# A change to a kernel

A Trainium2 kernel in raw Bass. Each change is traced through the code before it is run; then its result is given, and at the end why.

## The inputs

From the reference program:

~~~python
kernel_name = 'mk_gnn_preln_d4_gnn_r16_73e607'
~~~

The reference program's inputs, by name, type and shape:

~~~text
x: float32 [625, 512]
src: int32 [10625]
dst: int32 [10625]
edge_attr_64: float32 [10625, 64]
edge_type_2: int32 [10625]
L0_gnn_basis1: float32 [30, 512, 512]
L0_gnn_att1: float32 [2, 30]
L0_gnn_gate_w1: float32 [2, 512, 1]
L0_gnn_root1: float32 [512, 512]
L0_gnn_bias1: float32 [512]
L0_gnn_basis2: float32 [30, 512, 512]
L0_gnn_att2: float32 [2, 30]
L0_gnn_gate_w2: float32 [2, 512, 1]
L0_gnn_root2: float32 [512, 512]
L0_gnn_bias2: float32 [512]
L1_gnn_W_gcn: float32 [512, 512]
L1_gnn_b_gcn: float32 [512]
L1_gnn_W_dense: float32 [512, 512]
L1_gnn_b_dense: float32 [512]
L2_gnn_W1: float32 [1088, 512]
L2_gnn_b1: float32 [512]
L2_gnn_W2: float32 [512, 512]
L2_gnn_b2: float32 [512]
L2_gnn_W3: float32 [1024, 512]
L2_gnn_b3: float32 [512]
L2_gnn_W4: float32 [512, 512]
L2_gnn_b4: float32 [512]
L2_gnn_gamma: float32 [512]
L2_gnn_beta: float32 [512]
L3_gnn_W: float32 [512, 1024]
L3_gnn_b: float32 [512]
~~~

## The kernel

This version passes the check below. Parts that the changes do not touch are left out, as marked.

~~~python
import itertools
from contextlib import ExitStack
import numpy as np
import concourse.bass as bass
from concourse import mybir
F32 = mybir.dt.float32
F32R = mybir.dt.float32r
BF16 = mybir.dt.bfloat16
FP16 = mybir.dt.float16
I32 = mybir.dt.int32
ALU = mybir.AluOpType
ACT = mybir.ActivationFunctionType
AX_X = mybir.AxisListType.X
P = 128
N = 625
E = 10625
D = 512
ED = 64
NB = 30
NT = -(-N // P)
NP = NT * P
KT = D // P
ET = -(-E // P)
HALF = NP // 2
SUB = 28
# ... lines 26 to 28 left out
CLAMP = 1e9
NG = NT + 1
NS = ET + NT - 2
# ... lines 32 to 38 stand in the diff
def gnn_stack(nc, a, out):
    ctx = ExitStack()
    with ctx:
        def sb(name, shape, dt, where=ctx):
            return where.enter_context(nc.sbuf_tensor(name, shape, dt))
        TURN = (2, 3)
        sems = {}
        def sem(name):
            if name not in sems:
                sems[name] = nc.alloc_semaphore(name)
            return sems[name]
# ... lines 50 to 52 left out
            nc.all_engine_barrier()
        def above_zero(v):
            return not isinstance(v, int) or v > 0
# ... lines 56 to 62 stand in the diff
        PS = ctx.enter_context(nc.psum_tensor("PS", [P, 8, 512], F32))
        x_rows = sb("x_rows", [P, NT, D], F32)
        h_rows = sb("h_rows", [P, NT, D], F32)
        hT = sb("hT", [P, KT, NP], F32)
        ident = sb("ident", [P, P], F32)
        slot_of_col = sb("slot_of_col", [P, P], F32)
        chunk_of = sb("chunk_of", [1, 2, SC], I32)
# ... lines 70 to 74 left out
        def newton_rsqrt(dve, name, n, v, r0, tmp, r):
            nc.vector.tensor_tensor(tmp, r0, r0, ALU.mult).then_inc(sem(name), 1)
            dve.wait_ge(sem(name), n + 1)
            nc.vector.tensor_tensor(r, tmp, v, ALU.mult).then_inc(sem(name), 1)
            dve.wait_ge(sem(name), n + 2)
            nc.vector.tensor_scalar(tmp, r, -0.5, 1.5, ALU.mult, ALU.add).then_inc(sem(name), 1)
            dve.wait_ge(sem(name), n + 3)
            nc.vector.tensor_tensor(r, r0, tmp, ALU.mult).then_inc(sem(name), 1)
# ... lines 83 to 86 left out
        def norm_stats_dve(dve, q, src, ready=None):
            for c in range(NT):
                if ready:
                    dve.wait_ge(sem(ready), c + 1)
                nc.vector.bn_stats(stats[:, c, :], src[:, c, :]).then_inc(sem("norm_bn"), 1)
            for c in range(NT):
                dve.wait_ge(sem("norm_bn"), 2 * NT * q + c + 1)
                nc.vector.bn_aggr(moments[:, c, :], stats[:, c, :]).then_inc(sem("norm_bn"), 1)
            dve.wait_ge(sem("norm_bn"), 2 * NT * (q + 1))
            nc.vector.tensor_scalar(var_eps, moments[:, :, 1], EPS, None, ALU.add).then_inc(sem("norm_var"), 1)
        def norm_act(act, q):
            act.wait_ge(sem("norm_var"), q + 1)
            nc.scalar.activation(ln_var, var_eps, ACT.Ln).then_inc(sem("norm_ln"), 1)
            act.wait_ge(sem("norm_ln"), q + 1)
            nc.scalar.activation(rs0, ln_var, ACT.Exp, scale=-0.5).then_inc(sem("norm_est"), 1)
        def norm_rows_dve(dve, q, src, dst, relu=None):
            dve.wait_ge(sem("norm_est"), q + 1)
            newton_rsqrt(dve, "norm_newton", 4 * q, var_eps, rs0, rtmp, rstd)
            for c in range(NT):
                nc.vector.tensor_scalar(dst[:, c, :], src[:, c, :], moments[:, c, 0:1], rstd[:, c:c + 1],
                                        ALU.subtract, ALU.mult).then_inc(sem("norm_rows"), 1)
            if relu:
                for c in range(NT):
                    dve.wait_ge(sem("norm_rows"), NT * q + c + 1)
                    nc.vector.tensor_scalar(dst[:, c, :], dst[:, c, :], 0.0, None, ALU.max).then_inc(sem(relu), 1)
# ... lines 112 to 124 left out
        def rows_pe(pe, tag, terms, banks):
            for c in range(NT):
                if above_zero(c + 1 - len(banks)):
                    pe.wait_ge(sem(tag + "_ev"), c + 1 - len(banks))
                for n, (l, r) in enumerate(terms):
# ... lines 130 to 132 left out
        rec5_src = sb("rec5_src", [P, ET, 2], F32)
        slot_row = sb("slot_row", [P, 2, ET], I32)
        counts_rec = sb("counts_rec", [P, 2 * NT * NP], F32)
# ... lines 136 to 142 stand in the diff
            w_rel = [sb(f"w_rel{l}", [P, 2, KT, D], F32, early) for l in range(2)]
            ring1 = sb("ring1", [P, RING1, 4 * D], F32, early)
            ring2 = sb("ring2", [P, RING2, LOW * D], F32, early)
            y_more = sb("y_more", [P, 2, D], F32, early)
            stage = sb("stage", [P, STAGE, D], F32, early)
            root = sb("root", [P, KT, D], F32, early)
# ... lines 149 to 156 stand in the diff
            ends = sb("ends", [P, 2, ET], F32, early)
            kind = sb("kind", [P, ET], F32, early)
            att_col = [sb(f"att_col{l}", [QROWS, 2], F32, early) for l in range(2)]
            quarter = sb("quarter", [QROWS, 4], F32, early)
            mixer = [sb(f"mixer{l}", [QROWS, 32], F32, early) for l in range(2)]
            att2 = sb("att2", [P, 2 * NB], F32, early)
            gate_cols = sb("gate_cols", [P, KT, 4], F32, early)
            bgcn_col = sb("bgcn_col", [P, KT], F32, early)
            rec3_src = sb("rec3_src", [P, SUB, REC], F32, early)
            place = sb("place", [P, 2, ET], F32, early)
# ... lines 167 to 169 left out
            earlier = sb("earlier", [P, P], BF16, early)
            earlier_tile = sb("earlier_tile", [P, ET + 1], BF16, early)
            one_col = sb("one_col", [P, 1], BF16, early)
            sort_space = w_rel[1][:].rearrange("p r k o -> p (r k o)")
            sort_at = list(itertools.accumulate([0, NG * P, NG * ET, NG * (ET + 1), 2 * ET, 2 * ET, 2 * ET, 2 * SC, 2 * NG, 2 * NG, 2 * NG, NG, 2 * ET, 4 * SC, SC // 8, D // 2]))
# ... lines 175 to 178 left out
            group, slot, slot_tile = (part(j).rearrange("p (d t) -> p d t", d=2) for j in (3, 4, 5))
            chunk_f = part(6).rearrange("p (d t) -> p d t", d=2)
            tiles_of, first_tile, first_slot = (part(j).rearrange("p (d k) -> p d k", d=2) for j in (7, 8, 9))
            group_id = part(10)
            values = part(11).rearrange("p (j t) -> p j t", j=2)
            by_chunk = part(12).rearrange("p (j t) -> p j t", j=4)
# ... lines 185 to 191 stand in the diff
            def y(r, c):
                n = 2 * c + r
                return y_more[:, n, :] if n < 2 else ring1[:, 3 - (n - 2) // 4, (n - 2) % 4 * D:((n - 2) % 4 + 1) * D]
            bias1, bias2, bdense_row, b1_row = (rows_in[:, j, :] for j in range(4))
            deg, ln_deg, dinv0, dtmp, dinv = (small2[:, j, :] for j in range(5))
            SIDE, SORT_BANK, MOVE_BANK = 7, 5, 6
# ... lines 198 to 220 stand in the diff
            def _(pe):
                def solo(name):
                    if side:
                        pe.wait_ge(sem("side_ev"), len(side))
                    side[name] = len(side)
                    return SIDE
                def turn(name, alone):
                    n = len(side)
                    pe.wait_ge(sem("side_ev"), max(n - 2, alone))
# ... lines 230 to 237 stand in the diff
                        pe.wait_ge(sem("packing"), NT * g)
                        pe.wait_ge(sem("packed"), NT * g)
# ... lines 240 to 251 stand in the diff
                                     start=False, stop=False, skip_group_check=True).then_inc(sem("hot_used"), 1)
                def tile_sums():
                    pe.wait_ge(sem("in_group"), 3)
# ... lines 255 to 266 left out
                def mix(n, bank):
                    pe.wait_ge(sem(f"basis_in{slot_of[n]}"), 16 * times[n] + 16)
                    for c in range(4):
                        m = nc.tensor.matmul(PS[32 * c:32 * c + 32, bank, :], mixer[n // COLS1][:], ring1[0:QROWS, slot_of[n], c * D:(c + 1) * D],
                                             start=True, stop=True)
                    m.then_inc(sem("side_mm"), 1)
# ... lines 273 to 311 left out
                for e in range(ET):
# ... lines 313 to 316 left out
                    if e in T0_AT:
# ... lines 318 to 320 left out
                        turn_rows(c, solo(("T0", c)))
                    if e == G0_AT:
                        pe.wait_ge(sem("gate_in"), 16)
                        gates(0, range(NT), solo("G0"))
                    if e in R0_SORT:
                        c = R0_SORT.index(e)
                        pe.wait_ge(sem("root_in"), 16)
                        product(c, root, solo(("R0", c))).then_inc(sem("side_mm"), 1)
                pe.wait_ge(sem("words"), 1)
                for t in range(NS):
# ... lines 331 to 335 left out
                    if t in MIX_COUNT:
                        n = SORT_MIXED + MIX_COUNT.index(t)
                        mix(n, solo(piece(n)))
                    if t in R0_COUNT:
                        c = len(R0_SORT) + R0_COUNT.index(t)
                        product(c, root, solo(("R0", c))).then_inc(sem("side_mm"), 1)
                alone = len(side) + 2
                pe.wait_ge(sem("w_rel1_in"), 16)
                for n, (r, c) in enumerate(Y0):
                    if n == 2:
                        pe.wait_ge(sem("packed"), 3 * NT)
                    product(c, w_rel[0][:, r, :, :], solo(("Y0", r, c)) if n < 2 else turn(("Y0", r, c), alone)).then_inc(sem("side_mm"), 1)
                    for m in LATE_MIX.get(n, ()):
                        if n == 1:
                            pe.wait_ge(sem("packed"), 3 * NT)
                        mix(m, turn(piece(m), alone))
                for c in range(NT):
                    pe.wait_ge(sem("packing"), 2 * NT + c + 1)
                pe.wait_ge(sem("side_ev"), side["Y0", 1, NT - 1] + 1)
                for c in range(NT):
                    gathered(c, 0)
                    if c:
                        pe.wait_ge(sem("h1"), c)
                        turn_rows(c - 1, turn(("T1", c - 1), alone))
                for c in range(NT):
                    if c == 1:
                        pe.wait_ge(sem("h1"), NT)
                        turn_rows(NT - 1, turn(("T1", NT - 1), alone))
                    pe.wait_ge(sem("side_ev"), side["T1", c] + 1)
                    gates(1, (c,), turn(("G1", c), alone))
                    if c == 0:
                        pe.wait_ge(sem("w_rel2_in"), 32)
                        pe.wait_ge(sem("summed2"), 2 * NB)
                    for r in range(2):
                        product(c, w_rel[1][:, r, :, :], turn(("Y1", r, c), alone)).then_inc(sem("side_mm"), 1)
# ... lines 371 to 373 left out
                pe.wait_ge(sem("side_ev"), side["Y1", 1, NT - 1] + 1)
# ... lines 375 to 399 left out
                pe.wait_ge(sem("side_ev"), side["both", KT - 1] + 1)
                for c in range(NT):
                    pe.wait_ge(sem("side_ev"), side["T2", c] + 1)
                    product(c, w_both, turn(("YL", c), alone)).then_inc(sem("side_mm"), 1)
                pe.wait_ge(sem("adj"), NT)
                for c in range(NT):
                    pe.wait_ge(sem("x1"), c + 1)
                    for s in range(NT):
                        if c == 0:
                            pe.wait_ge(sem("side_ev"), side["YL", s] + 1)
# ... lines 410 to 415 left out
                for c in range(NT):
                    pe.wait_ge(sem("side_ev"), side["T3", c] + 1)
                    product(c, w_ij[0], turn(("tab0", c), alone)).then_inc(sem("side_mm"), 1)
# ... lines 419 to 424 left out
            def _(sp):
                w_of = lambda name: a[name].rearrange("(k p) o -> p k o", p=P)
                def load(n):
                    if last_in[n] is not None:
                        sp.wait_ge(sem("side_mm"), side[piece(last_in[n])] + 1)
                    src = a["basis1_rows"][n] if n < COLS1 else a["basis2_rows"][n - COLS1]
                    sp.dma_start(ring1[0:QROWS, slot_of[n], :], src).then_inc(sem(f"basis_in{slot_of[n]}"), 16)
                def store(n):
                    scratch, cols, j = (w1_dram, COLS1, n) if n < COLS1 else (w2_dram, COLS2, n - COLS1)
                    sp.wait_ge(sem("side_ev"), side[piece(n + 1)] + 1)
                    for c in range(4):
                        sp.dma_start(scratch[:, cols * c + j:cols * c + j + 2, :],
                                     stage[32 * c:32 * c + 8, n % STAGE:n % STAGE + 2, :]).then_inc(sem(f"w_out{n // 2 % (STAGE // 2)}"), 16)
                def load_low(b):
                    if b >= RING2:
                        sp.wait_ge(sem("summed2"), 2 * (b - RING2) + 2)
                    else:
                        sp.wait_ge(sem("pad_out"), 48)
                    sp.dma_start(ring2[:, b % RING2, :], a["basis2_low"][b]).then_inc(sem(f"low_in{b % RING2}"), 16)
                sp.dma_start(idx[:], a["edge_ends"]).then_inc(sem("idx_in"), 16)
                sp.dma_start(node_of_col[:], a["in_node_of_col"].broadcast_to((P, NP))).then_inc(sem("cols_in"), 16)
# ... lines 446 to 450 left out
                sp.dma_start(slot_of_col[:], a["in_slot_of_col"].broadcast_to((P, P))).then_inc(sem("slots_in"), 16)
# ... lines 452 to 454 left out
                sp.dma_start(x_rows[:, 0:NT - 1, :], a["in_x"][0:(NT - 1) * P, :]
                             .rearrange("(c p) f -> p c f", p=P)).then_inc(sem("x_in"), 16)
                sp.wait_ge(sem("x_zero"), 1)
                sp.dma_start(x_rows[0:N - (NT - 1) * P, NT - 1, :], a["in_x"][(NT - 1) * P:N, :]).then_inc(sem("x_in"), 16)
# ... lines 459 to 462 left out
                for n in range(RING1, COLS1 + COLS2):
                    load(n)
                    if n == W1_BEFORE:
                        for h in range(STAGE // 2):
                            sp.wait_ge(sem(f"w_out{h}"), 64 * pairs_of(h, COLS1))
                        sp.dma_start(w_rel[0][:].rearrange("p r k o -> p (r k) o"),
                                     w1_dram.rearrange("q p o -> p q o")).then_inc(sem("w_rel1_in"), 16)
                    if n % 2:
                        store(n - 5)
                    if n == 6:
# ... lines 473 to 491 stand in the diff
                sp.dma_start(root[:], w_of("L0_gnn_root2")).then_inc(sem("root_in"), 16)
                sp.wait_ge(sem("side_mm"), side["Y0", 1, NT - 1] + 1)
# ... lines 494 to 496 left out
                sp.wait_ge(sem("summed2"), 2 * NB)
                sp.dma_start(w_gcnT, a["w_gcnT"].rearrange("(k p) o -> p k o", p=P)).then_inc(sem("dense_in"), 16)
                sp.dma_start(w_dense, w_of("L1_gnn_W_dense")).then_inc(sem("dense_in"), 16)
# ... lines 500 to 503 left out
                for c in range(NT):
                    sp.wait_ge(sem("side_ev"), side["tab0", c] + 1)
# ... lines 506 to 510 left out
            def _(pool):
# ... lines 512 to 517 left out
                nc.gpsimd.memset(x_rows[:, NT - 1, :], 0.0).then_inc(sem("x_zero"), 1)
                nc.gpsimd.memset(blank, 0.0).then_inc(sem("blank"), 1)
                pool.wait_ge(sem("blank"), 1)
                for h in range(2):
# ... lines 522 to 532 stand in the diff
                    if p < 2:
                        pool.wait_ge(sem("sorted1"), 16 * SUB * (p + 1))
                        pool.dma_start(rec3_src[:], a["edge_rec"][:, part_of(p + 1), :]).then_inc(sem(f"rec3_in{p + 1}"), 16)
# ... lines 536 to 538 left out
            def _(dve):
                def move_hots(e):
                    if e >= HOT:
# ... lines 542 to 562 stand in the diff
                                            ALU.is_equal).then_inc(sem("one_hot"), 1)
                    nc.vector.tensor_scalar(is_src[:, t % HOT, :], node_of_col[:], by_chunk[:, 2, t:t + 1], by_chunk[:, 3, t:t + 1],
                                            ALU.is_equal, ALU.mult).then_inc(sem("one_hot"), 1)
                def groups():
# ... lines 567 to 571 left out
                    nc.vector.tensor_scalar(group, ends[:], 1.0 / P, -255.0 / 512, ALU.mult, ALU.add).then_inc(sem("group"), 1)
                    dve.wait_ge(sem("group"), 1)
                    nc.vector.tensor_scalar(group, group, ROUND, -ROUND, ALU.add, ALU.add).then_inc(sem("group"), 1)
                    dve.wait_ge(sem("group"), 2)
                    dve.wait_ge(sem("group_id"), 1)
                    dve.wait_ge(sem("in_group"), 1)
                    for d in range(2):
                        nc.vector.tensor_tensor(in_group[:, d, :, 0:ET], group[:, d, :].unsqueeze(1).broadcast_to((P, NG, ET)),
# ... lines 580 to 586 stand in the diff
                def records():
                    nc.vector.tensor_copy(rec5_src[:, :, 0].bitcast(I32), idx[:, :, 1]).then_inc(sem("rec_set"), 1)
                    nc.vector.tensor_scalar(rec5_src[:, :, 1], place[:, 0, :], 1.0, None, ALU.add).then_inc(sem("rec_set"), 1)
                    dve.wait_ge(sem("rec3_in0"), 16)
                    nc.vector.tensor_scalar(rec3_src[:, :, 2], place[:, 1, part_of(0)], 1.0, None, ALU.add).then_inc(sem("rec_set"), 1)
                def pack_chunks():
                    digit = chunk_f[:, 1, :].rearrange("p (j i) -> p j i", i=8)
                    dve.wait_ge(sem("chunk_f"), 4)
                    for i in range(7, -1, -1):
                        if i == 7:
                            nc.vector.tensor_copy(words_f, digit[:, :, i]).then_inc(sem("word_step"), 1)
                        else:
# ... lines 599 to 607 stand in the diff
                                          PS[0:ET, SORT_BANK, 0:2 * NG].unsqueeze(2).broadcast_to((ET, 2 * NG, P))).then_inc(sem("per_tile"), 1)
                    dve.wait_ge(sem("first_tile"), 1)
                    nc.vector.memset(first_tile[:, :, NG - 1], float(NS)).then_inc(sem("first_tile"), 1)
                def slots(d):
                    n, k, v = tiles_of[:, d, :], slot[:, d, :], slot_tile[:, d, :]
                    rank = PS[:, SORT_BANK, 0:NG * (ET + 1)].rearrange("p (k t) -> p k t", k=NG)
                    dve.wait_ge(sem("ranked"), 2 - d)
                    step = sem(f"slot_step{d}")
                    nc.vector.tensor_scalar(n, rank[:, :, ET], 1.0 / P, (P - 1) / P - 255.0 / 512, ALU.mult, ALU.add).then_inc(step, 1)
                    dve.wait_ge(step, 1)
                    nc.vector.tensor_scalar(n, n, ROUND, -ROUND, ALU.add, ALU.add).then_inc(step, 1)
                    dve.wait_ge(step, 2)
                    for j in range(1, NT):
                        nc.vector.tensor_tensor(first_tile[:, d, j:j + 1], first_tile[:, d, j - 1:j], tiles_of[:, d, j - 1:j],
                                                ALU.add).then_inc(step, 1)
                        dve.wait_ge(step, 2 + j)
                    dve.wait_ge(sem("first_tile"), 2)
                    nc.vector.tensor_scalar(first_slot[:, d, :], first_tile[:, d, :], float(P), None, ALU.mult).then_inc(step, 1)
                    dve.wait_ge(step, 7)
                    nc.vector.tensor_tensor(ranks, rank[:, :, 0:ET], first_slot[:, d, :].unsqueeze(2).broadcast_to((P, NG, ET)),
                                            ALU.add).then_inc(sem("rank_read"), 1)
                    dve.wait_ge(sem("rank_read"), 2 - d)
                    nc.vector.tensor_tensor(ranks, ranks, in_group[:, d, :, 0:ET], ALU.mult).then_inc(step, 1)
                    dve.wait_ge(step, 8)
                    nc.vector.tensor_reduce(k, ranks.rearrange("p k t -> p t k"), AX_X, ALU.add).then_inc(step, 1)
                    dve.wait_ge(step, 9)
                    nc.vector.tensor_scalar(v, k, 1.0 / P, -255.0 / 512, ALU.mult, ALU.add).then_inc(step, 1)
                    dve.wait_ge(step, 10)
                    nc.vector.tensor_scalar(v, v, ROUND, -ROUND, ALU.add, ALU.add).then_inc(step, 1)
                    dve.wait_ge(step, 11)
                    nc.vector.scalar_tensor_tensor(k, v, -float(P), k, ALU.mult, ALU.add).then_inc(step, 1)
                    dve.wait_ge(step, 12)
                    nc.vector.scalar_tensor_tensor(ranks[:, 0, :], k, float(SC), v, ALU.mult, ALU.add).then_inc(step, 1)
                    dve.wait_ge(step, 13)
                    nc.vector.tensor_copy(slot_row[:, d, :], ranks[:, 0, :]).then_inc(sem(f"slot_row{d}"), 1)
                def chunks(d):
                    f = chunk_f[:, d, :]
                    for j in range(1, NT):
                        if j == 1:
                            nc.vector.tensor_scalar(f, slot_of_col[:, 0:SC], first_tile[:, d, j:j + 1], None, ALU.is_gt).then_inc(sem("chunk_f"), 1)
                        else:
                            dve.wait_ge(sem("chunk_f"), 4 * (1 - d) + j - 1)
                            nc.vector.scalar_tensor_tensor(f, slot_of_col[:, 0:SC], first_tile[:, d, j:j + 1], f,
                                                           ALU.is_gt, ALU.add).then_inc(sem("chunk_f"), 1)
                    dve.wait_ge(sem("chunk_f"), 4 * (2 - d))
                    nc.vector.tensor_copy(chunk_of[0:1, d, :], f[0:1, :]).then_inc(sem("chunk_of"), 1)
                def unpack(g, c):
# ... lines 655 to 659 left out
                    nc.vector.tensor_scalar(w, v, 1.0 / PACK, -(PART * P / 2) / PACK, ALU.mult, ALU.add).then_inc(sem("ones_part"), 1)
# ... lines 661 to 663 left out
                    if g == 0:
                        nc.vector.scalar_tensor_tensor(counts[0][:, c, :], w, -PACK, v, ALU.mult, ALU.add).then_inc(sem("counts"), 1)
                    else:
                        dve.wait_ge(sem("counts"), n - NT + 1)
                        nc.vector.tensor_tensor(counts[1][:, c, :], counts[1][:, c, :], w, ALU.add).then_inc(sem("ones_read"), 1)
                        nc.vector.scalar_tensor_tensor(v, w, -PACK, v, ALU.mult, ALU.add).then_inc(sem("ones_read"), 1)
                        dve.wait_ge(sem("ones_read"), 2 * (n - NT) + 2)
                        nc.vector.tensor_tensor(counts[0][:, c, :], counts[0][:, c, :], v, ALU.add).then_inc(sem("counts"), 1)
                def sum2(n):
                    b, r = n // 2, n % 2
                    dve.wait_ge(sem(f"low_in{b % RING2}"), 16 * (b // RING2) + 16)
                    w = w_rel[1][:, r, 0:LOW, :].rearrange("p k o -> p (k o)")
                    scale = att2[:, r * NB + b:r * NB + b + 1]
                    if b == 0:
                        nc.vector.tensor_scalar(w, ring2[:, b % RING2, :], scale, None, ALU.mult).then_inc(sem("summed2"), 1)
                    else:
                        dve.wait_ge(sem("summed2"), n - 1)
                        nc.vector.scalar_tensor_tensor(w, ring2[:, b % RING2, :], scale, w, ALU.mult, ALU.add).then_inc(sem("summed2"), 1)
                def gate(name, n, cols):
                    dve.wait_ge(sem("side_ev"), side[name] + 1)
# ... lines 684 to 686 left out
                def norm_chunk(q, c):
                    s = NT * q + c
                    nc.vector.bn_stats(stats[:, c, :], x_rows[:, c, :]).then_inc(sem("chunk_bn"), 1)
# ... lines 690 to 695 left out
                    nc.vector.tensor_scalar(h_rows[:, c, :], x_rows[:, c, :], moments[:, c, 0:1], rstd[:, c:c + 1],
                                            ALU.subtract, ALU.mult).then_inc(sem("chunk_rows"), 1)
                dve.wait_ge(sem("idx_in"), 16)
                nc.vector.tensor_copy(ends[:, 0, :], idx[:, :, 0]).then_inc(sem("keys"), 1)
                nc.vector.tensor_copy(ends[:, 1, :], idx[:, :, 1]).then_inc(sem("keys"), 1)
                dve.wait_ge(sem("type_in"), 16)
                nc.vector.tensor_copy(kind[:], etype).then_inc(sem("keys"), 1)
                dve.wait_ge(sem("keys"), 3)
                nc.vector.tensor_scalar(kind[:], kind[:], 0.0, None, ALU.not_equal).then_inc(sem("keys"), 1)
# ... lines 705 to 710 left out
                for l in range(2):
                    for r in range(2):
                        nc.vector.tensor_scalar(mixer[l][:, 4 * r:4 * r + 4], quarter[:], att_col[l][:, r:r + 1], None,
                                                ALU.mult).then_inc(sem("mixer"), 1)
                nc.vector.memset(two[:], 2.0).then_inc(sem("two"), 1)
                nc.vector.memset(none, 0.0).then_inc(sem("zeros"), 1)
# ... lines 717 to 735 stand in the diff
                    for c in range(NT):
                        if t == PART + 5 + 2 * c:
# ... lines 738 to 747 stand in the diff
                for c in range(NT):
                    dve.wait_ge(sem("side_ev"), side["R0", c] + 1)
                    nc.vector.tensor_tensor(h_rows[:, c, :], h_rows[:, c, :], bias1, ALU.add).then_inc(sem("r0_bias"), 1)
                done = 0
                for c in range(NT):
                    for n in range(done, done + SUM2_BEFORE_H1[c]):
                        sum2(n)
                    done += SUM2_BEFORE_H1[c]
                    dve.wait_ge(sem("r0_bias"), c + 1)
                    dve.wait_ge(sem("o0_mm"), c + 1)
# ... lines 758 to 764 stand in the diff
                        for m in range(NT):
                            nc.vector.tensor_tensor(x_rows[:, m, :], x_rows[:, m, :], bias2, ALU.add).then_inc(sem("xb"), 1)
                nc.vector.tensor_tensor(all_edges[:], counts[0], counts[1], ALU.add).then_inc(sem("all_edges"), 1)
# ... lines 768 to 770 left out
                dve.wait_ge(sem("w_rel2_in"), 32)
                for k in range(KT):
                    nc.vector.tensor_scalar(bgcn_rep[:, k, :], slot_of_col[:], 0.0, bgcn_col[:, k:k + 1], ALU.mult,
# ... lines 774 to 778 left out
                for c in range(NT):
                    dve.wait_ge(sem("o1_mm"), c + 1)
                    dve.wait_ge(sem("xb"), c + 1)
                    nc.vector.tensor_tensor(x_rows[:, c, :], x_rows[:, c, :], PS[:, c, :], ALU.add).then_inc(sem("x1"), 1)
                    dve.wait_ge(sem("x1"), c + 1)
                    norm_chunk(0, c)
                for s in range(NT):
                    dve.wait_ge(sem("side_ev"), side["adj", (NT + 1) * s // 4] + 1)
                    own = adj[:, s, s * P:(s + 1) * P]
                    nc.vector.tensor_tensor(own, own, ident[:], ALU.add).then_inc(sem("adj"), 1)
                dve.wait_ge(sem("side_ev"), side["shift"] + 1)
                nc.vector.tensor_tensor(shift_row, shift_row, bdense_row, ALU.add).then_inc(sem("shift"), 1)
                dve.wait_ge(sem("shift"), 1)
                for c in range(NT):
                    dve.wait_ge(sem("chunk_rows"), c + 1)
                    nc.vector.tensor_tensor(x_rows[:, c, :], x_rows[:, c, :], shift_row, ALU.add).then_inc(sem("xs"), 1)
                for c in range(NT):
                    dve.wait_ge(sem("xs"), c + 1)
                    dve.wait_ge(sem("oL_mm"), c + 1)
                    if c == 0:
                        dve.wait_ge(sem("side_mm"), side["T2", NT - 1] + 1)
                    nc.vector.scalar_tensor_tensor(x_rows[:, c, :], PS[:, c, :], dinv[:, c:c + 1], x_rows[:, c, :],
                                                   ALU.mult, ALU.add).then_inc(sem("x2"), 1)
# ... lines 802 to 806 left out
                for c in range(NT):
                    dve.wait_ge(sem("side_mm"), side["T3", c] + 1)
                    nc.vector.tensor_scalar(h_rows[:, c, :], h_rows[:, c, :], 0.0, None, ALU.max).then_inc(sem("h3"), 1)
            @block.scalar
            def _(act):
                alone = side["Y0", 1, 0] + 1
# ... lines 813 to 816 left out
                def keep_stage(name, s):
                    bank = turned(name)
                    if s >= STAGE:
                        act.wait_ge(sem(f"w_out{s // 2 % (STAGE // 2)}"), 64 * (s // STAGE))
                    nc.scalar.copy(stage[:, s % STAGE, :], PS[:, bank, :]).then_inc(sem("side_ev"), 1)
                def pack(g):
                    act.wait_ge(sem("hot_used"), ET + PART * (g + 1))
# ... lines 824 to 828 left out
                    for c in range(NT):
                        bank, at = TAIL_OF(c)
                        nc.scalar.copy(packed[:, c, 512:NP], PS[:, bank, at:at + TAIL]).then_inc(sem("packed"), 1)
# ... lines 832 to 848 left out
                    nc.scalar.activation(ln_var[:, c:c + 1], var_eps[:, c:c + 1], ACT.Ln).then_inc(sem("chunk_ln"), 1)
                    act.wait_ge(sem("chunk_ln"), s + 1)
                    nc.scalar.activation(rs0[:, c:c + 1], ln_var[:, c:c + 1], ACT.Exp, scale=-0.5).then_inc(sem("chunk_est"), 1)
                act.preload_act_table_set("natural_log_exp_and_others")
                for n in range(MIX_FIRST):
                    keep_stage(piece(n), n)
                norm_act(act, 0)
                for e in range(ET):
                    if e in MIX_SORT:
                        n = MIX_FIRST + MIX_SORT.index(e)
                        keep_stage(piece(n), n)
                    if e in T0_AT:
                        c = T0_AT.index(e)
                        keep_turned(("T0", c), c, True)
                    if e == G0_AT:
                        gate_exp("G0", slice(0, 2 * NT))
                    if e in R0_SORT:
                        c = R0_SORT.index(e)
                        keep_product(("R0", c), h_rows[:, c, :])
                for t in range(NS):
                    if t % PART == PART - 1:
                        pack(t // PART)
                    if t in MIX_COUNT:
                        n = SORT_MIXED + MIX_COUNT.index(t)
                        keep_stage(piece(n), n)
                    if t in R0_COUNT:
                        c = len(R0_SORT) + R0_COUNT.index(t)
                        keep_product(("R0", c), h_rows[:, c, :])
                act.wait_ge(sem("gate"), 1)
                for n, (r, c) in enumerate(Y0):
# ... lines 879 to 931 left out
        with p3:
# ... lines 933 to 955 left out
            def _(sp):
# ... lines 957 to 966 left out
                sp.dma_start(rows_in2[:], a["in_rows_in2"].broadcast_to((P, 4 * D)).rearrange("p (r o) -> p r o", r=4)).then_inc(sem("rows2_in"), 16)
# ... lines 968 to 1008 left out
            def _(dve):
# ... lines 1010 to 1031 left out
                def one_hot(t):
# ... lines 1033 to 1171 left out
        with p45:
# ... lines 1173 to 1218 left out
            def _(dve):
# ... lines 1220 to 1272 left out
                def one_hot(t):
# ... lines 1274 to 1380 left out
            def _(pe):
# ... lines 1382 to 1422 left out
                def turn(j):
                    pe.wait_ge(sem("is_src5"), TURN_GROUP * (j + 1))
                    if j:
                        pe.wait_ge(sem("is_srcT"), j)
                    for g in range(TURN_GROUP):
                        m = nc.tensor.transpose(PS[:, TURN_BANK, g * P:(g + 1) * P], is_src5[:, (TURN_GROUP * j + g) % HOT5, :], ident[:])
                    m.then_inc(sem("turned"), 1)
# ... lines 1430 to 1477 left out
                chunks = {}
# ... lines 1479 to 1493 left out
def lay_out(inputs):
    g = {n: np.asarray(v) for n, v in inputs.items()}
    f32 = np.float32
    ends = np.full((ET * P, 2), NP, np.int32)
    ends[:E, 0], ends[:E, 1] = g["src"], g["dst"]
    kind = np.zeros((ET * P,), np.int32)
# ... lines 1500 to 1546 left out
~~~

## The check

Each version is built for the chip and then run in the instruction-level simulator with its race detector on. The run must end, and the outputs must be finite and agree with the reference within bounds. A version can fail by a data race, a semaphore race, a deadlock, NaN or inf, wrong values, a read of memory that it has not written, or a refusal by the build. The simulator fills memory that was never written with NaN and refuses most reads of bytes that still belong to an earlier tile. The race detector takes semaphore waits and drains, with what follows from them, as order. Queue order serves between TensorE's matmuls and transposes, except in the row-tile case below; on another engine it does not order a compute instruction's write after an earlier compute instruction's read, whatever the distance. It also counts as data races, when nothing orders them, two engines on one PSUM bank and 32-partition quadrant, reads included; two matmuls from different row tiles of one tiling mode into one bank and quadrant; and two Pool instructions in which different Q7 cores both read or both write the same 16 partitions, the cores being counted from each operand's start partition. A wait on an engine's compute instruction covers its earlier compute instructions. Most reads of SBUF or PSUM bytes last written under another tensor's name are refused, padding included.

## Change 1, to the kernel above

~~~diff
--- before.py
+++ after.py
@@ -32,7 +32,8 @@
 SC = NS + 1
 REC = 4 + ED
 ROUND = 12582912.0
-LOW = 2
+KIND = 1024.0
+LOW = 1
 PART = NS // 3
 assert ET == 3 * SUB and NS == 3 * PART and PART * P < PACK and (PACK + 1) * PART * P < 2**24 and NB * 4 <= QROWS
 TAIL = NP - 512
@@ -56,7 +57,7 @@
         def dram(name, shape, dt=F32):
             return nc.dram_tensor(name, shape, dt, kind="Internal").ap()
         w1_dram = dram("w1_scratch", (8, P, D))
-        w2_dram = dram("w2_scratch", (8, P // 2, D))
+        w2_dram = dram("w2_scratch", (8, (KT - LOW) * P // 4, D))
         tables = [[dram(f"table_{l}_{s}", (NP, D)) for s in "ij"] for l in (2, 3)]
         rec3_dram = dram("rec3_scratch", (P * SC, REC))
         rec5_dram = dram("rec5_scratch", (P * SC, 2))
@@ -136,7 +137,7 @@
         rec = counts_rec[:, 0:SC * REC].rearrange("p (t w) -> p t w", t=SC)
         early = ctx.enter_context(ExitStack())
         with early:
-            RING1, RING2, COLS1, COLS2, STAGE, HOT = 4, 4, 32, 16, 6, 6
+            RING1, RING2, COLS1, COLS2, STAGE, HOT = 4, 8, 32, 24, 6, 6
             part_of = lambda p: slice(SUB * p, SUB * (p + 1))
             pairs_of = lambda h, cols: len(range(h, cols // 2, STAGE // 2))
             counts = [counts_rec[:, NT * NP * r:NT * NP * (r + 1)].rearrange("p (c n) -> p c n", c=NT) for r in range(2)]
@@ -149,8 +150,8 @@
             rows_in = sb("rows_in", [P, 4, D], F32, early)
             packed = sb("packed", [P, NT, NP], F32, early)
             ones_part = sb("ones_part", [P, NP], F32, early)
-            is_slot = sb("is_slot", [P, HOT, P], BF16, early)
-            is_src = sb("is_src", [P, HOT, NP], BF16, early)
+            is_slot = sb("is_slot", [P, HOT, P], FP16, early)
+            is_src = sb("is_src", [P, HOT, NP], FP16, early)
             words = sb("words", [1, SC // 8], I32, early)
             node_of_col = sb("node_of_col", [P, NP], FP16, early)
             idx = sb("idx", [P, ET, 2], I32, early)
@@ -185,7 +186,7 @@
             words_f, none = part(13), part(14).bitcast(BF16)
             blank = ring2[:].rearrange("p b o -> p (b o)")[:, 0:SC // 2 * REC]
             adj = ring1[:, 0:2, :].rearrange("p b o -> p (b o)")[:, 0:NT * NP].rearrange("p (c n) -> p c n", c=NT)
-            w_gcnT, w_dense = (ring2[:, 2 * j:2 * j + 2, :].rearrange("p b (k o) -> p (b k) o", o=D) for j in range(2))
+            w_gcnT, w_dense = (ring2[:, 4 * j:4 * j + 4, :] for j in range(2))
             all_edges = packed
             w_both = packed[:].rearrange("p c n -> p (c n)")[:, 0:KT * D].rearrange("p (k o) -> p k o", k=KT)
             w_ij = [w_rel[0][:, r, :, :] for r in range(2)]
@@ -198,23 +199,21 @@
             TAIL_OF = lambda c: (5, c * TAIL) if c < 4 else (6, 0)
             tails = PS[:, 5:7, :].rearrange("p b (u o) -> p (b u) o", o=TAIL)
             NCOLS = COLS1 + COLS2
-            MIX_FIRST, MIX_SORT, MIX_COUNT = 6, range(2, ET, 7), range(1, NS, 4)
+            MIX_FIRST, MIX_SORT, MIX_COUNT = 6, range(2, ET, 6), tuple(t - (t == 57) for t in range(1, NS, 4))
             SORT_MIXED = MIX_FIRST + len(MIX_SORT)
             COUNT_MIXED = SORT_MIXED + len(MIX_COUNT)
-            T0_AT, G0_AT, R0_SORT, R0_COUNT = range(12, 37, 6), 44, (52, 66), (18, 40, 62)
-            FREE_AFTER = COUNT_MIXED + 1
-            slot_of = [n % RING1 if n < FREE_AFTER else (n - FREE_AFTER + 1) % 3 for n in range(NCOLS)]
+            T0_AT, G0_AT, R0_SORT, R0_COUNT = range(36, 61, 6), 66, (73, 82), (10, 28, 57)
+            Y0 = [(r, c) for c in range(NT) for r in range(2)]
+            LATE = (1, 1, 2, 2, 2, 2, 1, 1, 1, 1)
+            late_at = [COUNT_MIXED + sum(LATE[:n]) for n in range(len(Y0) + 1)]
+            LATE_MIX = {n: range(late_at[n], late_at[n + 1]) for n in range(len(Y0))}
+            slot_of = [n % 4 if n < late_at[2] else (n - late_at[2]) % 3 if n < late_at[6] else (n - late_at[6]) % 2 for n in range(NCOLS)]
             times = [slot_of[:n].count(slot_of[n]) for n in range(NCOLS)]
             last_in = [max((m for m in range(n) if slot_of[m] == slot_of[n]), default=None) for n in range(NCOLS)]
-            LATE_MIX = {1: (COUNT_MIXED,), 2: (COUNT_MIXED + 1,), 3: (COUNT_MIXED + 2,), 4: (COUNT_MIXED + 3,),
-                        5: (COUNT_MIXED + 4, COUNT_MIXED + 5), 6: (COUNT_MIXED + 6,), 7: (COUNT_MIXED + 7,)}
-            W1_BEFORE = 37
-            Y0 = [(r, c) for c in range(NT) for r in range(2)]
+            W1_BEFORE, LOW_FROM = 37, 40
             piece = lambda n: ("mix1", n) if n < COLS1 else ("mix2", n - COLS1)
-            SUM2_BEFORE_H1 = (38, 6, 6, 6, 4)
-            assert COUNT_MIXED + 8 == NCOLS and COLS1 < W1_BEFORE and sum(SUM2_BEFORE_H1) <= 2 * NB
-            assert max(n for n in range(NCOLS) if slot_of[n] == 3) < COUNT_MIXED
-            assert max(n for n in range(NCOLS) if slot_of[n] == 2) <= COUNT_MIXED + 5
+            SUM2_BEFORE_H1 = (16, 11, 11, 11, 11)
+            assert late_at[-1] == NCOLS and COLS1 < W1_BEFORE and sum(SUM2_BEFORE_H1) <= 2 * NB
             side = {}
             block = early.enter_context(nc.Block())
             @block.tensor
@@ -230,8 +229,8 @@
                     side[name] = n
                     return 5 + n % 3
                 def sort(e):
-                    pe.wait_ge(sem("one_hot"), 4 * e + 4)
-                    nc.tensor.matmul(PS[:, MOVE_BANK, 0:3 * SC], is_slot[:, e % HOT, :], is_src[:, e % HOT, 0:3 * SC],
+                    pe.wait_ge(sem("one_hot"), 3 * e + 3)
+                    nc.tensor.matmul(PS[:, MOVE_BANK, 0:2 * SC], is_slot[:, e % HOT, :], is_src[:, e % HOT, 0:2 * SC],
                                      start=(e == 0), stop=(e == ET - 1), skip_group_check=True).then_inc(sem("hot_used"), 1)
                 def clear(g):
                     if g:
@@ -240,12 +239,12 @@
                     else:
                         pe.wait_ge(sem("zeros"), 1)
                         pe.wait_ge(sem("rank_read"), 2)
-                        pe.wait_ge(sem("by_chunk"), 5)
+                        pe.wait_ge(sem("by_chunk"), 4)
                     for bank in range(7):
                         nc.tensor.matmul(PS[:, bank, 0:512 if bank < 6 else TAIL], none[:, 0:P], none[:, 0:512 if bank < 6 else TAIL],
                                          start=True, stop=False, skip_group_check=True)
                 def count(t, c):
-                    pe.wait_ge(sem("one_hot"), 4 * ET + 2 * t + 2)
+                    pe.wait_ge(sem("one_hot"), 3 * ET + 2 * t + 2)
                     nc.tensor.matmul(PS[:, bass.ds(c, 1), :].rearrange("p c o -> p (c o)"), is_slot[:, t % HOT, :], is_src[:, t % HOT, 0:512],
                                      start=False, stop=False, skip_group_check=True)
                     nc.tensor.matmul(tails[:, bass.ds(c, 1), :].rearrange("p c o -> p (c o)"), is_slot[:, t % HOT, :], is_src[:, t % HOT, 512:NP],
@@ -473,19 +472,20 @@
                         sp.dma_start(rec3_src[:], a["edge_rec"][:, part_of(0), :]).then_inc(sem("rec3_in0"), 16)
                     if n == 9:
                         sp.dma_start(root[:], w_of("L0_gnn_root1")).then_inc(sem("root_in"), 16)
+                    if 0 <= n - LOW_FROM < RING2:
+                        load_low(n - LOW_FROM)
                     if n == 20:
+                        sp.dma_start(rows_in[:], a["in_rows_in"].broadcast_to((P, 4 * D)).rearrange("p (r o) -> p r o", r=4)).then_inc(sem("rows_in"), 16)
                         sp.dma_start(att2[:], a["att2_row"].broadcast_to((P, 2 * NB))).then_inc(sem("att2_in"), 16)
                         sp.dma_start(bgcn_col[:], a["in_bgcn_col"]).then_inc(sem("bgcn_in"), 16)
                 for n in (COLS1 + COLS2 - 4, COLS1 + COLS2 - 2):
                     store(n)
-                sp.dma_start(rows_in[:], a["in_rows_in"].broadcast_to((P, 4 * D)).rearrange("p (r o) -> p r o", r=4)).then_inc(sem("rows_in"), 16)
-                for b in range(RING2):
-                    load_low(b)
                 for h in range(STAGE // 2):
                     sp.wait_ge(sem(f"w_out{h}"), 64 * pairs_of(h, COLS1 + COLS2))
                 sp.wait_ge(sem("chunk_of"), 2)
+                sp.wait_ge(sem("hot_used"), ET + NS)
                 for r in range(2):
-                    sp.dma_start(w_rel[1][:, r, LOW:KT, :], w2_dram[4 * r:4 * r + 4].rearrange("(k h) c o -> (h c) k o", h=2)).then_inc(sem("w_rel2_in"), 16)
+                    sp.dma_start(w_rel[1][:, r, LOW:KT, :], w2_dram[4 * r:4 * r + 4].rearrange("q c o -> (q c) o").rearrange("(k p) o -> p k o", p=P)).then_inc(sem("w_rel2_in"), 16)
                 for b in range(RING2, NB):
                     load_low(b)
                 sp.wait_ge(sem("side_mm"), side["R0", NT - 1] + 1)
@@ -522,11 +522,15 @@
                     pool.dma_start(rec3_dram.rearrange("(p t) w -> p (t w)", p=P)[:, h * SC // 2 * REC:(h + 1) * SC // 2 * REC],
                                    blank).then_inc(sem("pad_out"), 16)
                 pool.dma_start(rec5_dram.rearrange("(p t) w -> p (t w)", p=P), blank[:, 0:2 * SC]).then_inc(sem("pad_out"), 16)
+                def slots_of_part(p):
+                    pool.wait_ge(sem(f"rec3_in{p}"), 16)
+                    nc.gpsimd.tensor_scalar(rec3_src[:, :, 2], place[:, 1, part_of(p)], 1.0, None, ALU.add).then_inc(sem("rec_set"), 1)
                 pool.wait_ge(sem("pad_out"), 48)
                 pool.wait_ge(sem("rec_set"), 3)
                 pool.wait_ge(sem("slot_row1"), 1)
                 for p in range(3):
                     if p:
+                        slots_of_part(p)
                         pool.wait_ge(sem("rec_set"), 3 + p)
                     for t in range(SUB):
                         scatter(SUB * p + t, rec3_src[:, t, :])
@@ -542,21 +546,19 @@
                         dve.wait_ge(sem("hot_used"), e - HOT + 1)
                     nc.vector.tensor_scalar(is_slot[:, e % HOT, :], node_of_col[:, 0:P], slot[:, 1, e:e + 1], None,
                                             ALU.is_equal).then_inc(sem("one_hot"), 1)
-                    for j, value in enumerate((values[:, 0, :], values[:, 1, :], place[:, 0, :])):
+                    for j, value in enumerate((values[:, 0, :], values[:, 1, :])):
                         nc.vector.tensor_scalar(is_src[:, e % HOT, SC * j:SC * (j + 1)], node_of_col[:, 0:SC], slot_tile[:, 1, e:e + 1],
                                                 value[:, e:e + 1], ALU.is_equal, ALU.mult).then_inc(sem("one_hot"), 1)
                 def read_moved():
-                    moved = PS[:, MOVE_BANK, 0:3 * SC].rearrange("p (j t) -> p j t", j=3)
+                    moved = PS[:, MOVE_BANK, 0:2 * SC].rearrange("p (j t) -> p j t", j=2)
                     dst_s, kind_s, src_s, weight_s = (by_chunk[:, j, :] for j in range(4))
                     dve.wait_ge(sem("hot_used"), ET)
+                    nc.vector.tensor_scalar(kind_s, moved[:, 1, :], KIND, None, ALU.is_ge).then_inc(sem("by_chunk"), 1)
                     nc.vector.tensor_scalar(dst_s, moved[:, 0, :], -1.0, None, ALU.add).then_inc(sem("by_chunk"), 1)
-                    nc.vector.tensor_scalar(kind_s, moved[:, 1, :], 8.0, None, ALU.is_ge).then_inc(sem("by_chunk"), 1)
                     dve.wait_ge(sem("by_chunk"), 2)
-                    nc.vector.scalar_tensor_tensor(src_s, kind_s, -8.0, moved[:, 1, :], ALU.mult, ALU.add).then_inc(sem("by_chunk"), 1)
+                    nc.vector.scalar_tensor_tensor(src_s, kind_s, -KIND, moved[:, 1, :], ALU.mult, ALU.add).then_inc(sem("by_chunk"), 1)
                     nc.vector.tensor_scalar(weight_s, kind_s, PACK - 1.0, 1.0, ALU.mult, ALU.add).then_inc(sem("by_chunk"), 1)
-                    dve.wait_ge(sem("by_chunk"), 3)
-                    nc.vector.scalar_tensor_tensor(src_s, src_s, float(P), moved[:, 2, :], ALU.mult, ALU.add).then_inc(sem("by_chunk"), 1)
-                    dve.wait_ge(sem("by_chunk"), 5)
+                    dve.wait_ge(sem("by_chunk"), 4)
                 def count_hots(t):
                     dve.wait_ge(sem("hot_used"), ET + t - HOT + 1)
                     nc.vector.tensor_scalar(is_slot[:, t % HOT, :], node_of_col[:, 0:P], by_chunk[:, 0, t:t + 1], None,
@@ -580,7 +582,7 @@
                                                 group_id.unsqueeze(2).broadcast_to((P, NG, ET)), ALU.is_equal).then_inc(sem("in_group"), 1)
                 def places():
                     nc.vector.scalar_tensor_tensor(place[:], group, -float(P), ends[:], ALU.mult, ALU.add).then_inc(sem("place"), 1)
-                    nc.vector.scalar_tensor_tensor(values[:, 1, :], kind[:], 8.0, group[:, 0, :], ALU.mult, ALU.add).then_inc(sem("place"), 1)
+                    nc.vector.scalar_tensor_tensor(values[:, 1, :], kind[:], KIND, ends[:, 0, :], ALU.mult, ALU.add).then_inc(sem("place"), 1)
                     dve.wait_ge(sem("place"), 2)
                     nc.vector.tensor_scalar(values[:, 0, :], place[:, 1, :], 1.0, None, ALU.add).then_inc(sem("values"), 1)
                     dve.wait_ge(sem("values"), 1)
@@ -599,9 +601,6 @@
                             nc.vector.scalar_tensor_tensor(words_f, words_f, 8.0, digit[:, :, i], ALU.mult, ALU.add).then_inc(sem("word_step"), 1)
                         dve.wait_ge(sem("word_step"), 8 - i)
                     nc.vector.tensor_copy(words[:], words_f[0:1, :]).then_inc(sem("words"), 1)
-                def later_records(p):
-                    dve.wait_ge(sem(f"rec3_in{p}"), 16)
-                    nc.vector.tensor_scalar(rec3_src[:, :, 2], place[:, 1, part_of(p)], 1.0, None, ALU.add).then_inc(sem("rec_set"), 1)
                 def tile_counts():
                     dve.wait_ge(sem("tile_sums"), 1)
                     nc.vector.tensor_copy(per_tile[0:ET].rearrange("t d k p -> t (d k) p"),
@@ -717,19 +716,25 @@
                 tile_counts()
                 places()
                 slots(1)
-                dve.wait_ge(sem("x_in"), 32)
-                norm_stats_dve(dve, 0, x_rows)
-                chunks(1)
-                pack_chunks()
-                slots(0)
-                norm_rows_dve(dve, 0, x_rows, h_rows)
                 dve.wait_ge(sem("cols_in"), 16)
                 for e in range(ET):
                     move_hots(e)
-                    if e == 60:
+                    if e == 20:
+                        dve.wait_ge(sem("x_in"), 32)
+                        norm_stats_dve(dve, 0, x_rows)
+                    if e == 26:
+                        norm_rows_dve(dve, 0, x_rows, h_rows)
+                    if e == 40:
+                        slots(0)
+                    if e == 50:
+                        chunks(1)
+                    if e == 56:
+                        pack_chunks()
+                    if e == 64:
+                        records()
+                    if e == 76:
                         gate("G0", 1, slice(0, 2 * NT))
-                    if e == 66:
-                        records()
+                        chunks(0)
                 read_moved()
                 for t in range(NS):
                     count_hots(t)
@@ -738,10 +743,8 @@
                             unpack(0, c)
                         if t == 2 * PART + 5 + 2 * c:
                             unpack(1, c)
-                chunks(0)
                 for c in range(NT):
                     unpack(2, c)
-                later_records(1)
                 dve.wait_ge(sem("att2_in"), 16)
                 dve.wait_ge(sem("chunk_of"), 2)
                 dve.wait_ge(sem("rows_in"), 16)
@@ -758,7 +761,6 @@
                     nc.vector.tensor_tensor(h_rows[:, c, :], h_rows[:, c, :], PS[:, c, :], ALU.add).then_inc(sem("h1"), 1)
                 for n in range(done, 2 * NB):
                     sum2(n)
-                later_records(2)
                 for c in range(NT):
                     gate(("G1", c), c + 2, slice(2 * c, 2 * c + 2))
                     if c == 0:
~~~

### Trace

Step 1. The hunks in order.
- `LOW` goes 2→1 and `KIND` = 1024.0 appears.
- `w2_dram` becomes (8, 96, 512).
- `RING2` goes 4→8 and `COLS2` 16→24.
- `is_slot` and `is_src` go BF16→FP16.
- `w_gcnT` and `w_dense` become plain slices of `ring2`.
- The schedule tables `MIX_SORT`, `MIX_COUNT`, `T0_AT`, `G0_AT`, `R0_*`, `LATE_MIX` and `slot_of` are redrawn.
- `sort` moves two columns of values, so its `one_hot` count is 3 per tile. `clear` and `count` follow it.
- SP: `rows_in` and eight `load_low` calls move into the load loop, a `hot_used` wait appears, and the `w_rel2` load is respelled.
- Pool takes over the slots of record parts 1 and 2.
- DVE: `move_hots`, `read_moved` and `places` change. `norm_stats_dve`, `norm_rows_dve`, `slots(0)`, `chunks`, `pack_chunks` and `records` move into the tile loop, and `later_records` goes.

Step 2. Sizes. NT=5, ET=84, NS=87, SC=88, NG=6, PART=29, KT=4. `ring2` was 4×1024 words per partition and is now 8×512, the same. `blank` needs 44×68 = 2992 words of those 4096. `w_gcnT` is [P,4,512] with o=512, as the load of (k p) o with k=4 expects. `is_slot` and `is_src` keep two bytes per element. Space is unchanged.

Step 3. Do the tables close? `range(2, 84, 6)` has 14 members, so `SORT_MIXED` = 20. `range(1, 87, 4)` has 22 members, 57 becoming 56, so `COUNT_MIXED` = 42. `sum(LATE)` = 14 and 42+14 = 56 = 32+24, so the assert holds. 16+44 = 60 = 2·NB. The builder's asserts pass.

Step 4. Is FP16 exact here? `values[:, 1, :]` is at most 1024+640 = 1664, below 2048, so every integer is held. `read_moved` splits at 1024, and `ends` never reaches that alone. The matmul's two operands are both FP16, and the clear's two are both BF16. The definition of `PACK` is left out; the printed assert forces it above 3712 and below about 4519, and whether it is an exact FP16 value cannot be read off.

Step 5. The overlay of `sort_space` on `w_rel[1]`: `by_chunk` lies at words 2672–3024 and `none` at 3035–3291. The `w_rel2` load writes 512–2047 and 2560–4095, so both now lie under the DMA. Can it land while they are read? SP has `sp.wait_ge(sem("hot_used"), ET + NS)`. That count needs every `count`, each of which waited for `one_hot` from `count_hots`, so the DVE reads are behind it, and so are the clears that precede those matmuls on TensorE. That line closes the question. `sum2` with r=1 writes 2048–2559 (`slot_tile`, `chunk_f`, `first_tile` and others, parts of `slot` and `values` among them); DVE waits for `chunk_of` ≥ 2 and has waited for `hot_used` ≥ 84 in `read_moved`, which cover those reads.

Step 6. DRAM order of `w2_dram`. The old form read row h·64+c of (k h), which is flat row (q, c). The new form is `"q c o -> (q c) o"` then `"(k p) o -> p k o"`: the same flat order, 4×96 = 384 = 3×128. `store` reaches row 24·3+23 = 95, in bounds. How `lay_out` cuts `basis2_rows` and `basis2_low` is left out.

Step 7. Now the moved norm. Before, DVE issued `norm_stats_dve(dve, 0, x_rows)` ahead of the tile loop. Now it is under `if e == 20:`, after `move_hots(20)`. Who waits for it? ACT's unchanged code runs `for n in range(MIX_FIRST): keep_stage(piece(n), n)`, then `norm_act(act, 0)`, then its tile loop with `keep_stage` for `MIX_SORT`. `norm_act` opens with `act.wait_ge(sem("norm_var"), q + 1)`, that is ≥ 1. The increment is the last line of `norm_stats_dve`. So ACT stops with six stage pieces evacuated, `side_ev` = 6, until DVE passes e=20.

Step 8. Can PE feed DVE as far as e=20 with `side_ev` held at 6? `move_hots(e)` waits `hot_used` ≥ e−HOT+1 = e−5 for e ≥ 6. At e=20 that is 15, so PE must have finished sorts 0 to 14.

PE's loop body lines 313–316 are left out, but the `MIX_COUNT` branch is printed as `mix(n, solo(piece(n)))`, and ACT's loop evacuates piece 6 at e=2, piece 7 at e=8, piece 8 at e=14. `solo` waits `side_ev` ≥ `len(side)`. `turn` needs `alone`, which is assigned only after both loops, and it rotates over banks 5 to 7, while bank 6 is `MOVE_BANK` here; `solo` is the form available.

By hand:
- e=2: `len(side)` = 6, `side_ev` = 6, passes; piece 6 goes to bank 7.
- e=3 to 7: sorts proceed as `one_hot` arrives.
- e=8: piece 7 waits `side_ev` ≥ 7. The seventh increment is ACT's `keep_stage(piece(6), 6)`, which stands after `norm_act(act, 0)`. PE stops with `hot_used` = 9 at most (8 if the sort follows the mix).

Step 9. DVE then: `move_hots(13)` needs 8, `move_hots(14)` needs 9 and may pass, `move_hots(15)` needs 10 and does not. e=20 is never reached. The cycle is DVE `hot_used` → PE `side_ev` → ACT `norm_var` → DVE. Does anything else raise these? The printed `side_ev` increments for stage pieces are ACT copies; `hot_used` comes only from PE's `sort` and `count`; `norm_var` comes only from `norm_stats_dve`. The old code escaped because the stats stood before `move_hots(0)`. With the new `MIX_SORT` step of 6, the second mix still falls at e=8, well before 20.

Step 10. Remaining places, briefly. `chunk_f` counts 1–4 then 5–8 in the order chunks(1), chunks(0): consistent. `rec_set` takes 3 from DVE before Pool adds 4 and 5, after Pool's own wait for 3: ordered. `clear(0)` waits `by_chunk` ≥ 4, matching four increments. In `load_low`, `pad_out` ≥ 48 orders the ring against `blank`.

Step 11. Weighing. Nothing found makes the build refuse the kernel, and no race was found earlier in the run. The circular wait of steps 7 to 9 does not depend on timing, and it is met about fourteen tiles into the sort. The forecast is a hang; the only reserve is the omitted PE lines that place the mix inside the sort loop.

Verdict before the run: it deadlocks (chance of passing: 5 in 100).

### Result

The version deadlocked.

~~~text
DeadlockException: Deadlock detected!
simulate(): machine quiescent with 19 timeline(s) still parked — deadlock:
  core 0 I-144: parked on SemWait { wait: SyncWait { sync_type: semaphore, id: 106, ant_name: Some("side_ev"), wait_mode: sem_ge_imm, wait_value: Some(7), wait_reg: None }, receive_overhead_ns: 12 }
  core 0 I-3197: parked on SemWait { wait: SyncWait { sync_type: semaphore, id: 102, ant_name: Some("side_mm"), wait_mode: sem_ge_imm, wait_value: Some(8), wait_reg: None }, receive_overhead_ns: 0 }
  core 0 I-3528: parked on SemWait { wait: SyncWait { sync_type: semaphore, id: 171, ant_name: Some("rec_set"), wait_mode: sem_ge_imm, wait_value: Some(3), wait_reg: None }, receive_overhead_ns: 8 }
  core 0 I-4005: parked on SemWait { wait: SyncWait { sync_type: semaphore, id: 115, ant_name: Some("hot_used"), wait_mode: sem_ge_imm, wait_value: Some(10), wait_reg: None }, receive_overhead_ns: 7 }
[cut]
~~~

## Trying a fix

Steps 7 to 9 found this cycle. `side_ev` 7 is PE's second sort mix; `hot_used` 10 is `move_hots(15)`; ACT's `norm_var` wait is likely in the cut part. ACT's `norm_act(act, 0)` must move to e=20, keeping the DVE interleaving.

~~~diff
--- before.py
+++ after.py
@@ -855,6 +855,7 @@
                 for n in range(MIX_FIRST):
                     keep_stage(piece(n), n)
-                norm_act(act, 0)
                 for e in range(ET):
+                    if e == 20:
+                        norm_act(act, 0)
                     if e in MIX_SORT:
                         n = MIX_FIRST + MIX_SORT.index(e)
~~~

Before ACT waits for `norm_var` it now evacuates pieces 6, 7 and 8, so `side_ev` reaches 9. PE can pass its mix at e=20 and needs 10 only at e=26; DVE needs `hot_used` 15 at e=20 and 21 at e=26. No count changes. The remaining risk is a fault later in the redrawn schedule, in lines left out, or FP16 holding `PACK`, which is likely exact. Chance of passing: 77 in 100.

The patched version deadlocked.

~~~text
DeadlockException: Deadlock detected!
simulate(): machine quiescent with 5 timeline(s) still parked — deadlock:
  Core 0: PE waits for ACT, ACT waits for PE.
  Core 0: PE is stuck at I-2527 (EventSemaphore, just before kernel.py:269): side_ev (Sem106) is 54 and must be >= 55. ACT I-5479 (TensorCopy, kernel.py:823) would add 1, but comes 1 instruction after I-5478, where ACT is stuck; 74 more instructions would add to it.
  Core 0: ACT is stuck at I-5478 (EventSemaphore, just before kernel.py:823): side_mm (Sem102) is 54 and must be >= 55. PE I-2531 (Matmult, kernel.py:269) would add 1, but comes 4 instructions after I-2527, where PE is stuck; 74 more instructions would add to it.
[cut]
~~~

### A second try, on top of the first

The first fault is gone: PE and ACT have left the sort and count loops, and a fault it hid shows. Six first pieces, 14 + 5 + 1 + 2 side items in the sort and 22 + 3 in the count fill places 0 to 52, so PE's `alone` is 55. `("Y0", 0, 0)` takes place 53. The change's first 1 in `LATE` then puts piece 42 at place 54, through `turn`, which waits for `side_ev` ≥ 55: its own evacuation. ACT waits for that matmul, `side_mm` ≥ 55. Earlier `LATE_MIX` began at key 1, after both solo products. A repair must let no late piece in between them. Moving piece 42 to n=1 does so and keeps `late_at[2]`, `late_at[6]` and all slots; a solo mix would need PE's `alone` changed as well.

~~~diff
--- before.py
+++ after.py
@@ -205,5 +205,5 @@
             T0_AT, G0_AT, R0_SORT, R0_COUNT = range(36, 61, 6), 66, (73, 82), (10, 28, 57)
             Y0 = [(r, c) for c in range(NT) for r in range(2)]
-            LATE = (1, 1, 2, 2, 2, 2, 1, 1, 1, 1)
+            LATE = (0, 2, 2, 2, 2, 2, 1, 1, 1, 1)
             late_at = [COUNT_MIXED + sum(LATE[:n]) for n in range(len(Y0) + 1)]
             LATE_MIX = {n: range(late_at[n], late_at[n + 1]) for n in range(len(Y0))}
~~~

Y0's first two products take places 53 and 54, so both engines' `alone` is 55, reachable before pieces 42 and 43 go to banks 6 and 7, after the `packed` wait. The total stays 14, the assert holds, and ring slots keep their order. ACT likely walks the same `LATE_MIX`. Later races or wrong values from unprinted lines, such as the cut of `basis2_low`, remain the main risk. Chance of passing: 77 in 100.

The patched version passed the check.

The run confirms both moves together. The first move alone still deadlocked, and the second was not run without the first. The patched version was not run on a chip. The patch cures both circular waits. The first try's "must move to e=20" is too strong: by the printed code, any place in ACT's loop after piece 7 and no later than e=20 would also break the first circle. It gives up only the mix of piece 42 between the first two Y0 products. The second try's "A repair must let no late piece in between them" is too strong: its own solo mix, with `alone` raised, would also break the second circle. That ACT walks `LATE_MIX` rested on left-out lines.

## Why change 1 failed

Two rules decide this case, and both come from the code: a wait must not depend on an increment behind itself, and a count taken from a list must not ask for an item that is placed only after the wait.

Before the change, the stats stood before `move_hots(0)`, so ACT's `norm_act(act, 0)` depended on no sort.

The second rule was protected by `LATE_MIX` starting at key 1. PE's `alone = len(side) + 2` allows for the two solo Y0 products, and ACT's `alone = side["Y0", 1, 0] + 1` is the same number while nothing stands between them. The first 1 of `LATE` put a `turn` after only one of the products.

The engines' streams would block in the same circles on a chip; the Trainium skill's page "Debugging Trainium Hangs" names unsatisfiable waits as a cause of hangs. That is not run.

The trace in hindsight. The forecast was right. Steps 7 to 9 decided it, by the real cause of the first hang. One detail of step 1 is false: `records()` does not move into the tile loop, since it already stood there under `if e == 66:` and only moves to `if e == 64:`; nothing in steps 7 to 9 rests on it.

Step 8 left `hot_used` at 9 or 8; the parked wait for 10 means that `move_hots(14)` passed, so it was 9. Its placing of the mix inside the sort loop rested on lines left out, and the wait for `side_ev` 7 settles that. The failing run stopped before step 4's doubt about `PACK` and step 6's about `lay_out` mattered; the patched version ran to the end with outputs within the bounds, so neither does harm on these inputs.

The trace did not work through the first late mix. Step 3 closed the tables by their totals alone, which do not show where a late piece falls between the two solo products. The first try's run met that second hang.

To carry over. When a producer moves into a loop that another engine paces, find the consumer's wait on its own queue and check that nothing behind that wait is needed for the producer's loop to reach the new place. When a schedule table is redrawn, recount each wait whose number assumes what stands before it.
